# A change to a kernel

A Trainium2 kernel in raw Bass. Each change is traced through the code before it is run; then its result is given, and at the end why.

## The inputs

From the reference program:

~~~python
kernel_name = 'mk_seq_postln_d1_jaxref_r8_3a94c8'
~~~

The reference program's inputs, by name, type and shape:

~~~text
L0_attn_x: float32 [1, 2048, 128]
L0_attn_time_maa_x: float32 [128]
L0_attn_time_maa_w: float32 [128]
L0_attn_time_maa_k: float32 [128]
L0_attn_time_maa_v: float32 [128]
L0_attn_time_maa_r: float32 [128]
L0_attn_time_maa_g: float32 [128]
L0_attn_time_maa_w1: float32 [128, 160]
L0_attn_time_maa_w2: float32 [5, 32, 128]
L0_attn_time_decay: float32 [128]
L0_attn_time_decay_w1: float32 [128, 64]
L0_attn_time_decay_w2: float32 [64, 128]
L0_attn_time_faaaa: float32 [2, 64]
L0_attn_Wr: float32 [128, 128]
L0_attn_Wk: float32 [128, 128]
L0_attn_Wv: float32 [128, 128]
L0_attn_Wg: float32 [128, 128]
L0_attn_Wo: float32 [128, 128]
L0_attn_ln_w: float32 [128]
L0_attn_ln_b: float32 [128]
L0_ffn_Wqkv: float32 [6, 128, 3072]
L0_ffn_q_scale: float32 [6, 64]
L0_ffn_k_scale: float32 [6, 64]
L0_ffn_Wo: float32 [6, 1024, 128]
L0_ffn_ln_g: float32 [6, 128]
L0_ffn_ln_b: float32 [6, 128]
L0_ffn_W1: float32 [6, 128, 682]
L0_ffn_b1: float32 [6, 682]
L0_ffn_W2: float32 [6, 341, 128]
L0_ffn_b2: float32 [6, 128]
~~~

## The kernel

This version passes the check below. Parts that the changes do not touch are left out, as marked.

~~~python
from contextlib import ExitStack
import numpy as np
import concourse.bass as bass
from concourse import mybir
F32 = mybir.dt.float32
BF16 = mybir.dt.bfloat16
I32 = mybir.dt.int32
ALU = mybir.AluOpType
ACT = mybir.ActivationFunctionType
AX = mybir.AxisListType
TOKENS, DIM = 2048, 128
TILE = 128
TILES = TOKENS // TILE
HEADS, HEAD = 16, 64
PAIRS = HEADS // 2
INNER = HEADS * HEAD
DEPTH = 6
WINDOW = 32
BLOCKS = TILE // WINDOW
FFN = int(DIM * 4 * 2 / 3)
CHUNKS = [(0, 128), (128, 128), (256, FFN - 256)]
NC_ = len(CHUNKS)
STEPS = DEPTH * TILES
QK_SCALE = 8.0
LN_EPS = 1e-5
# ... lines 26 to 31 left out
F_W1, F_G, F_B = 0, 2 * NC_ * 128, 2 * NC_ * 128 + 1
F_W2 = F_G + 16
F_B1A = F_W2 + NC_ * DIM
F_B1G, F_B2 = F_B1A + NC_, F_B1A + 2 * NC_
F_COLS = F_B2 + 1
# ... lines 37 to 40 left out
def after(engine, semaphore, count):
    if not isinstance(count, int) or count > 0:
        engine.wait_ge(semaphore, count)
def stand_alone(engine, passed):
    engine.sem_inc(passed, 1)
# ... lines 46 to 71 left out
def layer_of(n):
    return n // TILES
def columns(n, count=1):
    return bass.ds(tile_of(n) * TILE + 1, TILE * count)
def columns_before(n, count=1):
    return bass.ds(tile_of(n) * TILE, TILE * count)
def build(nc, x, vectors, mix_w1, mix_w2, decay_w1, decay_w2, r_weights, r_norm, wqkv, wo, ffn, qk_scales,
          positions, carry, ident, band, level_masks, out):
    with ExitStack() as ctx:
# ... lines 81 to 84 left out
        xa = sb("xa", [128, TOKENS + 1])
        xb = sb("xb", [128, TOKENS + 1])
        x_tok = sb("x_tok", [128, TILES, DIM])
        identity = sb("identity", [128, 128])
        identity_bf = sb("identity_bf", [128, 128], BF16)
# ... lines 90 to 92 left out
        ones = sb("ones", [128, 128])
        minus_half = sb("minus_half", [128, 8])
        w_qkv = sb("w_qkv", [128, 3 * INNER])
        w_o = sb("w_o", [128, PAIRS, DIM])
        w_ffn = sb("w_ffn", [128, F_COLS])
# ... lines 98 to 100 left out
        proj_a = ctx.enter_context(nc.psum_tensor("proj_a", [128, 2, 512], F32))
        proj_b = ctx.enter_context(nc.psum_tensor("proj_b", [128, 2, 512], F32))
        att = ctx.enter_context(nc.psum_tensor("att", [128, 2, 512], F32))
        turn = ctx.enter_context(nc.psum_tensor("turn", [128, 2, 512], F32))
        constants_in = sem("constants_in")
        passed = sem("passed")
# ... lines 107 to 109 left out
        q_in, k_in, v_in, wo_in, up_in, down_in = (
# ... lines 111 to 127 left out
def time_mix(nc, ctx, given):
    x, vectors, mix_w1, mix_w2, decay_w1, decay_w2, r_weights, r_norm, ident, band, level_masks = (
        given[k] for k in ("x", "vectors", "mix_w1", "mix_w2", "decay_w1", "decay_w2", "r_weights", "r_norm",
                           "ident", "band", "level_masks"))
    xa, xb, x_tok, identity, identity_bf, band_f, band_bf, averager, ones, minus_half = (
        given[k] for k in ("xa", "xb", "x_tok", "identity", "identity_bf", "band_f", "band_bf", "averager",
                           "ones", "minus_half"))
    proj_a, proj_b, att, turn = (given[k] for k in ("proj_a", "proj_b", "att", "turn"))
    constants_in, constants_made, x_in, passed = (
# ... lines 137 to 141 left out
    with ExitStack() as own:
# ... lines 143 to 224 left out
        k_turned, state_add = att[:, 1, 384:512], turn[:, 0, 128:256]
# ... lines 226 to 228 left out
        with nc.Block() as block:
# ... lines 230 to 309 left out
            def _(dve):
# ... lines 311 to 338 left out
                def step(i, odd, mix_next, weigh, finish):
# ... lines 340 to 430 left out
                    if mix_next:
# ... lines 432 to 435 left out
                        dve.tensor_scalar(rf_bonus[p][:, :], proj_b[:, 0, 0:TILE], vec[:, V_BONUS:V_BONUS + 1], None,
                                          ALU.mult).then_inc(s_rb, 1)
                        dve.tensor_copy(kf[p][:, :], proj_b[:, 0, TILE:2 * TILE]).then_inc(s_k, 1)
                    if finish:
# ... lines 440 to 442 left out
                        dve.tensor_scalar(x_one[:, :], res[:, :], moments2[:, 0:1], rstd2[:, 0:1],
                                          ALU.subtract, ALU.mult).then_inc(s_one, 1)
                    if mix_next:
                        dve.wait_ge(s_gt, m + 1)
                        after(dve, s_gate, m)
                        dve.tensor_scalar(gate_s[:, :], gate_t[:, :], 0.5, 0.5, ALU.mult, ALU.add).then_inc(s_gs, 1)
# ... lines 449 to 456 left out
                    if weigh:
                        dve.wait_ge(s_su, i + 1)
                        dve.wait_ge(s_scaled, i * 3 * LEVELS + 3 * LEVELS)
                        for h in range(R_HEADS):
                            part = slice(R_HEAD * h, R_HEAD * h + R_HEAD)
                            dve.scalar_tensor_tensor(state[part, part], state[part, part], decay[LEVELS - 1][part, 0:1],
                                                     state_add[part, part],
                                                     ALU.mult, ALU.add).then_inc(s_state, 1)
                run(dve, step)
            @block.tensor
            def _(pe):
                pe.wait_ge(constants_in, 32)
                for g in range(4):
# ... lines 470 to 472 left out
                    for j in range(4):
                        mm = pe.transpose(turn[:, g % 2, TILE * j:TILE * j + TILE], x_tok[:, 4 * g + j, :], identity[:, :])
                    mm.then_inc(x_turned, 1)
# ... lines 476 to 478 left out
                def level(j, r_buffer, odd):
                    for h in range(R_HEADS):
                        rows = slice(R_HEAD * h, R_HEAD * h + R_HEAD)
                        for q in range(BLOCKS):
                            cols = slice(WINDOW * q, WINDOW * q + WINDOW)
                            mm = pe.matmul(att[cols, h, WINDOW * j:WINDOW * j + WINDOW], kf[odd][rows, cols],
                                           r_buffer[rows, cols], start=True, stop=True)
                    mm.then_inc(s_level, 1)
# ... lines 487 to 490 left out
                def step(i, odd, mix_next, weigh, finish):
# ... lines 492 to 531 left out
                    if weigh:
# ... lines 533 to 538 left out
                        for h in range(R_HEADS):
                            rows = slice(R_HEAD * h, R_HEAD * h + R_HEAD)
                            for q in (0, 2):
                                now = slice(WINDOW * q, WINDOW * q + WINDOW)
                                later = slice(WINDOW * q + WINDOW, WINDOW * q + 2 * WINDOW)
                                mm = pe.matmul(level_32[now, h, :], kf[odd][rows, now], rf[odd][rows, later],
                                               start=True, stop=True)
                        mm.then_inc(s_level, 1)
                        pe.wait_ge(s_scaled, i * 3 * LEVELS + 18)
                        stand_alone(pe, passed)
                        for h in range(R_HEADS):
                            rows = slice(R_HEAD * h, R_HEAD * h + R_HEAD)
                            mm = pe.matmul(level_64[0:64, h, :], kf[odd][rows, 0:64], rf[odd][rows, 64:128],
                                           start=True, stop=True)
                        mm.then_inc(s_level, 1)
# ... lines 554 to 564 left out
                    if weigh:
                        pe.wait_ge(s_scaled, i * 3 * LEVELS + 21)
                        pe.wait_ge(s_cut, i + 1)
                        pe.transpose(k_turned, kf[odd][:, :], identity[:, :]).then_inc(s_kturn, 1)
# ... lines 569 to 576 left out
                    if weigh:
# ... lines 578 to 581 left out
                        for h in range(R_HEADS):
                            part = slice(R_HEAD * h, R_HEAD * h + R_HEAD)
                            mm = pe.matmul(turn[:, 0, part], coef[:, h, :], v_tok[odd][:, part],
                                           start=False, stop=(h == 1))
                        mm.then_inc(s_y, 1)
# ... lines 587 to 589 left out
def layers(nc, ctx, given):
    w_qkv, w_o, w_ffn, where, carry_scale, scales = (
        given[k] for k in ("w_qkv", "w_o", "w_ffn", "where", "carry_scale", "scales"))
    tables_in, q_in, k_in, v_in, wo_in, up_in, down_in = (
# ... lines 594 to 596 left out
    xa, xb, identity, identity_bf, band_bf, averager, ones, minus_half = (
        given[k] for k in ("xa", "xb", "identity", "identity_bf", "band_bf", "averager", "ones", "minus_half"))
    bank_a, bank_b, bank_s, bank_t = (given[k] for k in ("proj_a", "proj_b", "att", "turn"))
    passed = given["passed"]
    with ExitStack() as own:
# ... lines 602 to 605 left out
        TWO = 2 * TILE
# ... lines 607 to 619 left out
        q_t = sb("q_t", [128, PAIRS, TILE])
        k_t = sb("k_t", [128, PAIRS, WINDOW + TILE])
        v_tok = [sb(f"val{i}", [128, 2, PAIRS, HEAD]) for i in range(2)]
        v_win = [sb(f"v_win{i}", [128, BLOCKS, PAIRS * HEAD]) for i in range(2)]
        row_max = sb("row_max", [128, HEADS])
        logits = sb("logits", [128, 2, PAIRS, 2 * WINDOW])
        probs = sb("probs", [128, PAIRS, 2, 2 * WINDOW])
# ... lines 627 to 630 left out
        o_t = sb("o_t", [128, PAIRS, TILE])
        shift_f = sb("shift_f", [128, TWO])
        dev = sb("dev", [128, TWO])
        dev_sq = sb("dev_sq", [128, TWO])
        var_f = sb("var_f", [128, 2])
        rstd_f = sb("rstd_f", [128, 2])
        rstd_diag = sb("rstd_diag", [128, 2, TILE])
        norm_n = sb("norm_n", [128, TWO])
        normed = sb("normed", [128, TWO])
# ... lines 640 to 651 left out
        rotated_in = [sem("q_rotated"), sem("k_rotated")]
        q_turned, q_laid = sem("q_turned"), sem("q_laid")
        k_turned, k_laid, k_carried = sem("k_turned"), sem("k_laid"), sem("k_carried")
        v_laid, v_spread = sem("v_laid"), sem("v_spread")
        scored, maxed, centred, weighed = sem("scored"), sem("maxed"), sem("centred"), sem("weighed")
        massed, mass_inverted = sem("massed"), sem("mass_inverted")
        p_turned, p_laid, mixed, scaled_out = sem("p_turned"), sem("p_laid"), sem("mixed"), sem("scaled_out")
        o_turned, o_laid, attended, xb_ready = sem("o_turned"), sem("o_laid"), sem("attended"), sem("xb_ready")
        f_shifted, dev_made, deviated, dev_squared = (
            sem(k) for k in ("f_shifted", "dev_made", "deviated", "dev_squared"))
        var_made, var_kept, rstd_made, rstd_laid, rstd_spread, scaled_f, normed_f = (
            sem(k) for k in ("var_made", "var_kept", "rstd_made", "rstd_laid", "rstd_spread", "scaled_f", "normed_f"))
        widened, gelued, gated, narrowed, xa_ready = (
            sem(k) for k in ("widened", "gelued", "gated", "narrowed", "xa_ready"))
        XA_BASE = 8
# ... lines 667 to 686 left out
        with nc.Block() as block:
            @block.sync
            def _(sp):
                def spread(m, odd):
# ... lines 691 to 695 left out
                    for par in range(2):
# ... lines 697 to 699 left out
                        for w in range(BLOCKS):
                            sp.dma_start(v_win[odd][own_rows, w, :],
                                         flat[0][WINDOW * w:WINDOW * w + WINDOW, :]).then_inc(v_spread, 16)
                            before = flat[0][WINDOW * (w - 1):WINDOW * w, :] if w else flat[1][TILE - WINDOW:TILE, :]
                            sp.dma_start(v_win[odd][base:base + WINDOW, w, :], before).then_inc(v_spread, 16)
# ... lines 705 to 714 left out
                with sp.Fori(1, DEPTH) as layer:
# ... lines 716 to 721 left out
                    load_when(load_wo, attended, first, layer)
                    spread(first + 1, 1)
                    spread(first + 2, 0)
                    load_when(load_up, widened, layer * (NC_ * TILES // 2), layer)
                    spread(first + 3, 1)
                    spread(first + 4, 0)
                    load_when(load_down, xa_ready, layer * (TILES // 2) + XA_BASE, layer)
# ... lines 729 to 733 left out
            def _(pool):
                pool.wait_ge(tables_in, 48)
                def shift_input(m, odd, pairs_done):
                    after(pool, v_projected, 2 * (m - 1))
                    pool.wait_ge(xa_ready, XA_BASE + pairs_done)
                    pool.tensor_copy(shift_a[odd][0:64, :], xa[0:64, columns(m)]).then_inc(shifted, 1)
                    pool.tensor_copy(shift_a[odd][64:128, :], xa[64:128, columns_before(m)]).then_inc(shifted, 1)
                    pool.wait_ge(shifted, 2 * m + 2)
                def cross(j, p, odd):
                    pool.wait_ge(united[j], p + 1)
                    after(pool, rotated_in[j], p)
                    u, a = halves(unit[j]), halves(across[j])
                    for half in range(2):
                        table = turns[odd][:, 2 * j + 1, 32 * half:32 * half + 32].unsqueeze(1).broadcast_to(
                            [128, HEADS, 32])
                        pool.tensor_tensor(a[:, :, 1 - half, :], u[:, :, half, :], table, ALU.mult)\
                            .then_inc(acrossed[j], 1)
                def add_turned(j, p):
                    pool.wait_ge(alonged[j], p + 1)
                    pool.wait_ge(acrossed[j], 2 * p + 2)
                    after(pool, (q_turned, k_turned)[j], 2 * p)
                    pool.tensor_tensor(rotated[j][:, :, :], along[j][:, :, :], across[j][:, :, :],
                                       ALU.add).then_inc(rotated_in[j], 1)
                shift_input(0, 0, -XA_BASE + 1)
                def step(s, h, odd, live):
                    p, mine = s + 1, 1 - odd
                    if live["p"]:
# ... lines 761 to 763 left out
                        pool.tensor_tensor(turns[mine][:, :, :], where[:, tile_of(p), :, :], scales[:, layer_of(p), :, :],
                                           ALU.mult).then_inc(table_made, 1)
                        pool.wait_ge(table_made, p + 1)
                    if live["norm"]:
                        pool.wait_ge(xb_ready, s - 1)
                        after(pool, dev_made, h + 1)
                        after(pool, rotated_in[1], p if live["p"] else STEPS)
                        after(pool, rstd_made, h + 1)
                        pool.tensor_copy(shift_f[0:64, :], xb[0:64, columns(s - 3, 2)]).then_inc(f_shifted, 1)
                        pool.tensor_copy(shift_f[64:128, :], xb[64:128, columns_before(s - 3, 2)]).then_inc(f_shifted, 1)
# ... lines 774 to 776 left out
                    if live["p"]:
                        cross(0, p, mine)
                        pool.tensor_tensor(along[0][:, :, :], unit[0][:, :, :],
                                           turns[mine][:, 0, :].unsqueeze(1).broadcast_to([128, HEADS, HEAD]),
                                           ALU.mult).then_inc(alonged[0], 1)
                        add_turned(0, p)
                        cross(1, p, mine)
                    if live["norm"]:
                        pool.wait_ge(var_kept, h + 2)
                        after(pool, rstd_laid, 2 * (h + 1))
                        pool.tensor_tensor(rstd_f[:, :], var_f[:, :], minus_half[:, 0:2], ALU.pow).then_inc(rstd_made, 1)
                    if live["p"]:
                        add_turned(1, p)
                run(pool, step)
            @block.scalar
            def _(act):
                def step(s, h, odd, live):
                    p, a, b, mine = s + 1, s, s - 1, 1 - odd
                    def square(j):
                        act.wait_ge((q_projected, k_projected)[j], p + 1)
# ... lines 797 to 802 stand in the diff
                            act.wait_ge(widened, NC_ * h + i + 1)
                            after(act, gated, NC_ * h)
                            act.activation(gelu[0:size, i, :], up_out(i)[0:size, TWO:], ACT.Gelu,
                                           bias=w_ffn[0:size, F_B1G + i:F_B1G + i + 1]).then_inc(gelued, 1)
                    if live["b"]:
                        for j in range(2):
                            act.wait_ge(p_turned, 2 * b + j + 1)
# ... lines 810 to 847 stand in the diff
                        act.activation(k_t[:, :, 0:WINDOW], k_t[:, :, TILE:TILE + WINDOW], ACT.Copy,
                                       scale=carry_scale[:, 0:1]).then_inc(k_carried, 1)
                    if live["p"]:
                        act.wait_ge(v_projected, 2 * p + 2)
                        after(act, v_spread, 256 * p)
# ... lines 853 to 863 stand in the diff
                        act.copy(dev[:, :], bank_b[:, 0, 0:TWO]).then_inc(deviated, 1)
                        after(act, var_made, h + 1)
                        act.activation(dev_sq[:, :], bank_b[:, 0, 0:TWO], ACT.Square).then_inc(dev_squared, 1)
                run(act, step)
            @block.vector
            def _(dve):
                dve.memset(k_t[:, :, 0:WINDOW], 0.0).then_inc(cleared, 1)
                dve.memset(v_tok[1][TILE - WINDOW:TILE, :, :, :], 0.0).then_inc(cleared, 1)
                dve.sem_inc(xa_ready, XA_BASE)
                dve.memset(magic[:, :, :], float(np.array(0x5F3759DF, np.int32).view(np.float32))).then_inc(centre_made, 1)
                dve.tensor_tensor(centre[:, :], identity[:, :], averager[:, :], ALU.subtract).then_inc(centre_made, 1)
# ... lines 875 to 877 left out
                def step(s, h, odd, live):
                    p, a, b, mine = s + 1, s, s - 1, 1 - odd
                    def sum_squares(j):
                        dve.wait_ge(squared[j], p + 1)
                        after(dve, rooted, ROOT_OPS * p)
                        dve.tensor_reduce(sums[:, j, :], squares[j][:, :, :], AX.X, ALU.add).then_inc(summed[j], 1)
                    def divide_out(par):
                        dve.wait_ge(mixed, 2 * b + par + 1)
                        dve.wait_ge(mass_inverted, b + 1)
                        after(dve, o_turned, 2 * b)
# ... lines 888 to 893 stand in the diff
                        after(dve, acrossed[j], 2 * p)
                        dve.tensor_tensor(unit[j][:, :, :], by_head((bank_a, bank_b)[j]),
                                          inv_norm[:, j, :].unsqueeze(2).broadcast_to([128, HEADS, HEAD]),
                                          ALU.mult).then_inc(united[j], 1)
                    if live["b"]:
                        dve.wait_ge(weighed, 2 * b + 2)
                        after(dve, mass_inverted, b)
                        dve.tensor_reduce(mass[:, :], probs[:, :, :, :].rearrange("p a b c -> p (a b) c"), AX.X,
                                          ALU.add).then_inc(massed, 1)
                        dve.wait_ge(massed, b + 1)
                        after(dve, scaled_out, 2 * b)
                        dve.reciprocal(inv_mass[:, :], mass[:, :]).then_inc(mass_inverted, 1)
                    if live["down"]:
                        for i, (_, size) in enumerate(CHUNKS):
                            dve.wait_ge(gelued, NC_ * h + i + 1)
                            after(dve, narrowed, h)
# ... lines 910 to 919 stand in the diff
                    if live["b"]:
                        divide_out(0)
                        divide_out(1)
                    if live["p"]:
                        dve.wait_ge(summed[0], p + 1)
                        dve.wait_ge(summed[1], p + 1)
                        after(dve, united[1], p)
                        inverse_root(dve, range(ROOT_OPS), sums[:, :, :], sums_min[:, :, :], inv_norm[:, :, :],
                                     [w[:, :, :] for w in root_work], magic[:, :, :], rooted, ROOT_OPS * p)
# ... lines 929 to 944 stand in the diff
                        after(dve, rotated_in[1], p)
# ... lines 946 to 964 stand in the diff
                pe.wait_ge(centre_made, 2)
                mask_first, mask_other = 0, 1
                def transposes(bank, buffer, j, signal):
                    for i in range(4 * j, 4 * j + 4):
                        mm = pe.transpose(bank[:, TILE * (i % 4):TILE * (i % 4) + TILE], buffer[:, TILE * i:TILE * i + TILE],
                                          identity[:, :])
                    mm.then_inc(signal, 1)
                rotated_flat = [r[:, :, :].rearrange("p h e -> p (h e)") for r in rotated]
                probs_flat = probs[:, :, :, :].rearrange("p a b c -> p (a b c)")
                heads_flat = heads_out[:, :, :, :].rearrange("p a b e -> p (a b e)")
                diag_flat = rstd_diag[:, :, :].rearrange("p a t -> p (a t)")
                values = w_qkv[:, 2 * INNER:].rearrange("i (a b e) -> i b a e", a=PAIRS, b=2)
                def step(s, h, odd, live):
                    p, a, b, mine = s + 1, s, s - 1, 1 - odd
                    def widen(i):
                        size = CHUNKS[i][1]
                        for half in range(2):
                            col = F_W1 + NC_ * 128 * half + 128 * i
                            mm = pe.matmul(up_out(i)[0:size, TWO * half:TWO * half + TWO], w_ffn[:, col:col + size],
                                           normed[:, :], start=True, stop=True)
# ... lines 985 to 990 stand in the diff
                        pe.wait_ge(shifted, 2 * p + 2)
                        pe.wait_ge(q_in, (layer_of(p) + 1) * 16)
                        after(pe, v_laid, p)
                        stand_alone(pe, passed)
                        for half in range(2):
# ... lines 996 to 1004 stand in the diff
                        if odd:
# ... lines 1006 to 1012 stand in the diff
                            base = INNER + 512 * half
                            mm = pe.matmul(bank_b[:, half, :], shift_a[mine][:, :], w_qkv[:, base:base + 512],
# ... lines 1015 to 1027 stand in the diff
                        stand_alone(pe, passed)
                        for a_ in range(PAIRS):
                            for w in range(BLOCKS):
                                for par in range(2):
                                    rows = slice(HEAD * par, HEAD * par + HEAD)
                                    mm = pe.matmul(bank_s[WINDOW * w:WINDOW * w + WINDOW, par, HEAD * a_:HEAD * a_ + HEAD],
                                                   p_t[rows, a_, WINDOW * w:WINDOW * w + WINDOW],
                                                   v_win[mine][rows, w, HEAD * a_:HEAD * a_ + HEAD], start=True, stop=True)
# ... lines 1036 to 1060 stand in the diff
                                    if (a_, w) == (PAIRS - 1, BLOCKS - 1):
# ... lines 1062 to 1072 stand in the diff
                        pe.wait_ge(v_in, (layer_of(p) + 1) * 16)
                        stand_alone(pe, passed)
                        for par in range(2):
                            pe.matmul(bank_a[:, par, :].rearrange("p (a e) -> p a e", a=PAIRS), shift_a[mine][:, :],
                                      values[:, par, :, :], start=True, stop=True).then_inc(v_projected, 1)
                        pe.wait_ge(united[1], p + 1)
                        stand_alone(pe, passed)
                    if live["down"]:
                        pe.wait_ge(gated, NC_ * (h + 1))
                        for i, (_, size) in enumerate(CHUNKS):
                            mm = pe.matmul(bank_b[:, 1, 0:TWO], w_ffn[0:size, F_W2 + DIM * i:F_W2 + DIM * i + DIM],
                                           hidden[0:size, i, :], start=(i == 0), stop=(i == NC_ - 1))
                        mm.then_inc(narrowed, 1)
                    if live["norm"]:
                        pe.wait_ge(f_shifted, 2 * (h + 2))
# ... lines 1088 to 1106 stand in the diff
                        pe.wait_ge(dev_squared, h + 2)
                        for j in range(2):
                            mm = pe.matmul(bank_b[:, 0, TWO + j:TWO + j + 1], dev_sq[:, TILE * j:TILE * j + TILE],
# ... lines 1110 to 1115 stand in the diff
    xa, x_tok, identity, out, att, turn = (given[k] for k in ("xa", "x_tok", "identity", "out", "att", "turn"))
    minus_half = given["minus_half"]
    GROUP = 4
    with ExitStack() as own:
        def sb(name, shape, dtype=F32):
            return own.enter_context(nc.sbuf_tensor(name, shape, dtype))
        def sem(name):
            return ctx.enter_context(nc.semaphore(name))
        total = sb("total", [128, TILES, DIM])
# ... lines 1125 to 1132 left out
        with nc.Block() as block:
            @block.tensor
            def _(pe):
                for g in range(TILES // GROUP):
                    for j in range(GROUP):
                        t = GROUP * g + j
                        mm = pe.transpose(banks[g][:, DIM * j:DIM * j + DIM], xa[:, 1 + TILE * t:1 + TILE * t + TILE],
                                          identity[:, :])
                    mm.then_inc(l_turned, 1)
            @block.vector
            def _(dve):
                for g in range(TILES // GROUP):
                    tiles = slice(GROUP * g, GROUP * g + GROUP)
                    dve.wait_ge(l_turned, g + 1)
                    dve.tensor_tensor(total[:, tiles, :], banks[g].rearrange("p (t c) -> p t c", t=GROUP),
                                      x_tok[:, tiles, :], ALU.add).then_inc(l_added, 1)
# ... lines 1149 to 1155 left out
                    dve.tensor_scalar(var_l[:, tiles], moment[:, tiles, 1], LN_EPS, None, ALU.add).then_inc(l_var, 1)
                for g in range(TILES // GROUP):
                    dve.wait_ge(l_rstd, g + 1)
                    for t in range(GROUP * g, GROUP * g + GROUP):
                        dve.tensor_scalar(final[:, t, :], total[:, t, :], moment[:, t, 0:1], rstd_l[:, t:t + 1],
                                          ALU.subtract, ALU.mult).then_inc(l_final, 1)
            @block.gpsimd
            def _(pool):
                for g in range(TILES // GROUP):
                    tiles = slice(GROUP * g, GROUP * g + GROUP)
# ... lines 1166 to 1169 left out
            def _(sp):
                for g in range(TILES // GROUP):
                    tiles = slice(GROUP * g, GROUP * g + GROUP)
# ... lines 1173 to 1176 left out
def position_tables():
    half = np.arange(0, HEAD, 2, dtype=np.float64)
    freq = 1.0 / 10000.0 ** (half / HEAD)
    t = np.arange(TOKENS, dtype=np.float64)
    angle = t[:, None] * freq[None, :]
    base = (half + 0.4 * HEAD) / (1.4 * HEAD)
    power = ((t % TILE) - TILE // 2) / (WINDOW // 2)
    scale = base[None, :] ** power[:, None]
    cos, sin = np.cos(angle), np.sin(angle)
    sign = np.concatenate([np.ones(HEAD // 2), -np.ones(HEAD // 2)])
    both = lambda a: np.concatenate([a, a], -1)
    tables = ROOT_SCALE * np.stack([both(cos * scale) * QK_SCALE, both(sin * scale) * sign * QK_SCALE,
                                    both(cos / scale), both(sin / scale) * sign], 1)
    tables = tables.reshape(TILES, TILE, 4, HEAD).transpose(1, 0, 2, 3)
    carry = np.tile(np.concatenate([base, base]) ** (TILE // (WINDOW // 2)), 2)[:, None]
# ... lines 1192 to 1238 left out
~~~

## The check

Each version is built for the chip and then run in the instruction-level simulator with its race detector on. The run must end, and the outputs must be finite and agree with the reference within bounds. A version can fail by a data race, a semaphore race, a deadlock, NaN or inf, wrong values, a read of memory that it has not written, or a refusal by the build. The simulator fills memory that was never written with NaN and refuses most reads of bytes that still belong to an earlier tile.

## Change 1, to the kernel above

~~~diff
--- before.py
+++ after.py
@@ -797,6 +797,11 @@
                         after(act, summed[j], p)
                         act.activation(squares[j][:, :, :], by_head((bank_a, bank_b)[j]), ACT.Square)\
                             .then_inc(squared[j], 1)
+                    def weigh(par):
+                        act.wait_ge(centred, 2 * a + par + 1)
+                        after(act, p_turned, 2 * a)
+                        after(act, massed, a)
+                        act.activation(probs[:, :, par, :], logits[:, par, :, :], ACT.Exp).then_inc(weighed, 1)
                     if live["down"]:
                         act.wait_ge(down_in, (layer_of(s - 5) + 1) * 32)
                         for i, (_, size) in enumerate(CHUNKS):
@@ -810,38 +815,33 @@
                             after(act, mixed, 2 * b)
                             act.copy(p_t[:, 4 * j:4 * j + 4, :], bank_s[:, j, :].rearrange("p (a t) -> p a t", t=TILE))\
                                 .then_inc(p_laid, 1)
+                    if live["p"]:
+                        square(0)
+                    if live["a"]:
+                        for j in range(2):
+                            act.wait_ge(q_turned, 2 * a + j + 1)
+                            after(act, scored, 2 * a)
+                            act.copy(q_t[:, 4 * j:4 * j + 4, :], bank_t[:, j, :].rearrange("p (a t) -> p a t", t=TILE))\
+                                .then_inc(q_laid, 1)
+                    if live["p"]:
+                        square(1)
+                    if live["a"]:
+                        for j in range(2):
+                            act.wait_ge(k_turned, 2 * a + j + 1)
+                            after(act, k_carried, a)
+                            act.copy(k_t[:, 4 * j:4 * j + 4, WINDOW:], bank_t[:, j, :].rearrange("p (a t) -> p a t", t=TILE))\
+                                .then_inc(k_laid, 1)
                     if live["up"]:
                         act.wait_ge(rstd_made, h + 2)
                         after(act, rstd_spread, h + 1)
                         for j in range(2):
                             act.activation(rstd_diag[:, j, :], identity[:, :], ACT.Copy, scale=rstd_f[:, j:j + 1])\
                                 .then_inc(rstd_laid, 1)
-                    if live["p"]:
-                        square(0)
-                    if live["up"]:
-                        act.wait_ge(scaled_f, h + 2)
-                        act.wait_ge(up_in, (layer_of(s - 4) + 1) * 48)
-                        after(act, widened, NC_ * (h + 1))
-                        act.activation(normed[:, :], norm_n[:, :], ACT.Identity, bias=w_ffn[:, F_B:F_B + 1],
-                                       scale=w_ffn[:, F_G:F_G + 1]).then_inc(normed_f, 1)
-                    if live["p"]:
-                        square(1)
-                    if live["a"]:
-                        for j in range(2):
-                            act.wait_ge(q_turned, 2 * a + j + 1)
-                            after(act, scored, 2 * a)
-                            act.copy(q_t[:, 4 * j:4 * j + 4, :], bank_t[:, j, :].rearrange("p (a t) -> p a t", t=TILE))\
-                                .then_inc(q_laid, 1)
-                        for j in range(2):
-                            act.wait_ge(k_turned, 2 * a + j + 1)
-                            after(act, k_carried, a)
-                            act.copy(k_t[:, 4 * j:4 * j + 4, WINDOW:], bank_t[:, j, :].rearrange("p (a t) -> p a t", t=TILE))\
-                                .then_inc(k_laid, 1)
                     if live["b"]:
                         for j in range(2):
                             act.wait_ge(o_turned, 2 * b + j + 1)
                             after(act, attended, b)
-                            act.copy(o_t[:, 4 * j:4 * j + 4, :], bank_t[:, j, :].rearrange("p (a t) -> p a t", t=TILE))\
+                            act.copy(o_t[:, 4 * j:4 * j + 4, :], bank_s[:, j, :].rearrange("p (a t) -> p a t", t=TILE))\
                                 .then_inc(o_laid, 1)
                     if live["a"]:
                         act.wait_ge(scored, 2 * a + 2)
@@ -853,11 +853,15 @@
                         act.copy(v_tok[mine][:, :, :, :], bank_a[:, :, :].rearrange("p a (h e) -> p a h e", e=HEAD))\
                             .then_inc(v_laid, 1)
                     if live["a"]:
-                        for par in range(2):
-                            act.wait_ge(centred, 2 * a + par + 1)
-                            after(act, p_turned, 2 * a)
-                            after(act, massed, a)
-                            act.activation(probs[:, :, par, :], logits[:, par, :, :], ACT.Exp).then_inc(weighed, 1)
+                        weigh(0)
+                    if live["up"]:
+                        act.wait_ge(scaled_f, h + 2)
+                        act.wait_ge(up_in, (layer_of(s - 4) + 1) * 48)
+                        after(act, widened, NC_ * (h + 1))
+                        act.activation(normed[:, :], norm_n[:, :], ACT.Identity, bias=w_ffn[:, F_B:F_B + 1],
+                                       scale=w_ffn[:, F_G:F_G + 1]).then_inc(normed_f, 1)
+                    if live["a"]:
+                        weigh(1)
                     if live["norm"]:
                         act.wait_ge(dev_made, h + 2)
                         after(act, scaled_f, h + 1)
@@ -888,6 +892,16 @@
                         dve.tensor_tensor(heads_out[:, :, par, :], bank_s[:, par, :].rearrange("p (a e) -> p a e", e=HEAD),
                                           inv_mass[:, :].rearrange("p (a b) -> p a b", b=2)[:, :, par].unsqueeze(2)
                                           .broadcast_to([128, PAIRS, HEAD]), ALU.mult).then_inc(scaled_out, 1)
+                    def centre_scores(par):
+                        heads = slice(PAIRS * par, PAIRS * par + PAIRS)
+                        scores = bank_t[:, par, :].rearrange("p (a c) -> p a c", a=PAIRS)
+                        dve.wait_ge(scored, 2 * a + par + 1)
+                        dve.tensor_reduce(row_max[:, heads], scores, AX.X, ALU.max).then_inc(maxed, 1)
+                        dve.wait_ge(maxed, 2 * a + par + 1)
+                        after(dve, weighed, 2 * a)
+                        dve.tensor_tensor(logits[:, par, :, :], scores,
+                                          row_max[:, heads].unsqueeze(2).broadcast_to([128, PAIRS, 2 * WINDOW]),
+                                          ALU.subtract).then_inc(centred, 1)
                     def unite(j):
                         dve.wait_ge(rooted, ROOT_OPS * p + ROOT_OPS)
                         after(dve, alonged[j], p)
@@ -910,10 +924,6 @@
                             dve.scalar_tensor_tensor(hidden[0:size, i, :], up_out(i)[0:size, 0:TWO],
                                                      w_ffn[0:size, F_B1A + i:F_B1A + i + 1], gelu[0:size, i, :],
                                                      ALU.add, ALU.mult).then_inc(gated, 1)
-                    if live["up"]:
-                        dve.wait_ge(rstd_spread, h + 2)
-                        after(dve, normed_f, h + 1)
-                        dve.tensor_tensor(norm_n[:, :], dev[:, :], bank_b[:, 0, 0:TWO], ALU.mult).then_inc(scaled_f, 1)
                     if live["p"]:
                         sum_squares(0)
                         sum_squares(1)
@@ -929,16 +939,26 @@
                         unite(0)
                         unite(1)
                     if live["a"]:
-                        for par in range(2):
-                            heads = slice(PAIRS * par, PAIRS * par + PAIRS)
-                            scores = bank_s[:, par, :].rearrange("p (a c) -> p a c", a=PAIRS)
-                            dve.wait_ge(scored, 2 * a + par + 1)
-                            dve.tensor_reduce(row_max[:, heads], scores, AX.X, ALU.max).then_inc(maxed, 1)
-                            dve.wait_ge(maxed, 2 * a + par + 1)
-                            after(dve, weighed, 2 * a)
-                            dve.tensor_tensor(logits[:, par, :, :], scores,
-                                              row_max[:, heads].unsqueeze(2).broadcast_to([128, PAIRS, 2 * WINDOW]),
-                                              ALU.subtract).then_inc(centred, 1)
+                        centre_scores(0)
+                    if live["up"]:
+                        dve.wait_ge(rstd_spread, h + 2)
+                        after(dve, normed_f, h + 1)
+                        dve.tensor_tensor(norm_n[:, :], dev[:, :], bank_s[:, 1, 0:TWO], ALU.mult).then_inc(scaled_f, 1)
+                    if live["a"]:
+                        centre_scores(1)
+                    if live["down"]:
+                        dve.wait_ge(narrowed, h + 1)
+                        dve.scalar_tensor_tensor(xa[:, columns(s - 5, 2)], bank_b[:, 1, 0:TWO], w_ffn[:, F_B2:F_B2 + 1],
+                                                 xb[:, columns(s - 5, 2)], ALU.add, ALU.add).then_inc(xa_ready, 1)
+                    if live["b"]:
+                        dve.wait_ge(attended, b + 1)
+                        dve.tensor_tensor(xb[:, columns(b)], bank_s[:, 0, 0:TILE], xa[:, columns(b)], ALU.add)\
+                            .then_inc(xb_ready, 1)
+                    if live["norm"]:
+                        dve.wait_ge(var_made, h + 2)
+                        after(dve, rstd_made, h + 1)
+                        dve.tensor_scalar(var_f[:, :], bank_b[:, 0, TWO:TWO + 2], LN_EPS, None, ALU.add)\
+                            .then_inc(var_kept, 1)
                     if live["p"]:
                         dve.wait_ge(united[1], p + 1)
                         dve.wait_ge(table_made, p + 1)
@@ -946,19 +966,6 @@
                         dve.tensor_tensor(along[1][:, :, :], unit[1][:, :, :],
                                           turns[mine][:, 2, :].unsqueeze(1).broadcast_to([128, HEADS, HEAD]),
                                           ALU.mult).then_inc(alonged[1], 1)
-                    if live["down"]:
-                        dve.wait_ge(narrowed, h + 1)
-                        dve.scalar_tensor_tensor(xa[:, columns(s - 5, 2)], bank_b[:, 1, 0:TWO], w_ffn[:, F_B2:F_B2 + 1],
-                                                 xb[:, columns(s - 5, 2)], ALU.add, ALU.add).then_inc(xa_ready, 1)
-                    if live["b"]:
-                        dve.wait_ge(attended, b + 1)
-                        dve.tensor_tensor(xb[:, columns(b)], bank_t[:, 0, 0:TILE], xa[:, columns(b)], ALU.add)\
-                            .then_inc(xb_ready, 1)
-                    if live["norm"]:
-                        dve.wait_ge(var_made, h + 2)
-                        after(dve, rstd_made, h + 1)
-                        dve.tensor_scalar(var_f[:, :], bank_b[:, 0, TWO:TWO + 2], LN_EPS, None, ALU.add)\
-                            .then_inc(var_kept, 1)
                 run(dve, step)
             @block.tensor
             def _(pe):
@@ -985,6 +992,8 @@
                         mm.then_inc(widened, 1)
                     if live["b"]:
                         pe.wait_ge(weighed, 2 * b + 2)
+                        after(pe, xb_ready, b)
+                        stand_alone(pe, passed)
                         for j in range(2):
                             transposes(bank_s[:, j, :], probs_flat, j, p_turned)
                     if live["p"]:
@@ -996,9 +1005,14 @@
                             mm = pe.matmul(bank_a[:, half, :], shift_a[mine][:, :], w_qkv[:, 512 * half:512 * half + 512],
                                            start=True, stop=True)
                         mm.then_inc(q_projected, 1)
-                    if live["up"]:
-                        pe.wait_ge(rstd_laid, 2 * (h + 2))
-                        pe.matmul(bank_b[:, 0, 0:TWO], ones[:, :], diag_flat, start=True, stop=True).then_inc(rstd_spread, 1)
+                    if live["a"]:
+                        pe.wait_ge(rotated_in[0], a + 1)
+                        after(pe, centred, 2 * a)
+                        stand_alone(pe, passed)
+                        transposes(bank_t[:, 0, :], rotated_flat[0], 0, q_turned)
+                        if live["down"]:
+                            pe.wait_ge(gated, NC_ * (h + 1))
+                        transposes(bank_t[:, 1, :], rotated_flat[0], 1, q_turned)
                     if live["p"]:
                         pe.wait_ge(k_in, (layer_of(p) + 1) * 16)
                         after(pe, united[1], p)
@@ -1006,7 +1020,7 @@
                             after(pe, gated, NC_ * (h + 1))
                         else:
                             if live["up"]:
-                                pe.wait_ge(scaled_f, h + 2)
+                                pe.wait_ge(var_kept, h + 2)
                             after(pe, xa_ready, XA_BASE + h + 1 if not isinstance(h, int) or h >= 0 else 0)
                         stand_alone(pe, passed)
                         for half in range(2):
@@ -1015,13 +1029,10 @@
                                            start=True, stop=True)
                         mm.then_inc(k_projected, 1)
                     if live["a"]:
-                        pe.wait_ge(rotated_in[0], a + 1)
-                        after(pe, xb_ready, b)
-                        stand_alone(pe, passed)
-                        transposes(bank_t[:, 0, :], rotated_flat[0], 0, q_turned)
-                        if live["down"]:
-                            pe.wait_ge(gated, NC_ * (h + 1))
-                        transposes(bank_t[:, 1, :], rotated_flat[0], 1, q_turned)
+                        pe.wait_ge(rotated_in[1], a + 1)
+                        for j in range(2):
+                            pe.wait_ge(q_laid, 2 * a + j + 1)
+                            transposes(bank_t[:, j, :], rotated_flat[1], j, k_turned)
                     if live["b"]:
                         pe.wait_ge(p_laid, 2 * b + 2)
                         pe.wait_ge(v_spread, 256 * b + 256)
@@ -1036,25 +1047,18 @@
                                     if (a_, w) == (PAIRS - 1, BLOCKS - 1):
                                         mm.then_inc(mixed, 1)
                     if live["a"]:
-                        pe.wait_ge(rotated_in[1], a + 1)
-                        for j in range(2):
-                            pe.wait_ge(q_laid, 2 * a + j + 1)
-                            transposes(bank_t[:, j, :], rotated_flat[1], j, k_turned)
                         which = (mask_first if a % TILES == 0 else mask_other) if isinstance(a, int) \
                             else (tile_of(a) + 15) // 16
                         band = band_bf[:, which, :].unsqueeze(1).broadcast_to([128, PAIRS, 2 * WINDOW])
                         pe.wait_ge(k_laid, 2 * a + 2)
-                        if live["b"]:
-                            pe.wait_ge(scaled_out, 2 * b + 2)
-                        stand_alone(pe, passed)
                         for par in range(2):
-                            pe.matmul(bank_s[:, par, :].rearrange("p (a c) -> p a c", a=PAIRS), identity_bf[:, :], band,
+                            pe.matmul(bank_t[:, par, :].rearrange("p (a c) -> p a c", a=PAIRS), identity_bf[:, :], band,
                                       start=True, stop=False, skip_group_check=True)
                         for a_ in range(PAIRS):
                             for w in range(BLOCKS):
                                 for par in range(2):
                                     rows = slice(HEAD * par, HEAD * par + HEAD)
-                                    mm = pe.matmul(bank_s[WINDOW * w:WINDOW * w + WINDOW, par, HEAD * a_:HEAD * a_ + HEAD],
+                                    mm = pe.matmul(bank_t[WINDOW * w:WINDOW * w + WINDOW, par, HEAD * a_:HEAD * a_ + HEAD],
                                                    q_t[rows, a_, WINDOW * w:WINDOW * w + WINDOW],
                                                    k_t[rows, a_, WINDOW * w:WINDOW * w + 2 * WINDOW],
                                                    start=False, stop=True, skip_group_check=True)
@@ -1062,11 +1066,8 @@
                                         mm.then_inc(scored, 1)
                     if live["b"]:
                         pe.wait_ge(scaled_out, 2 * b + 2)
-                        if not live["a"]:
-                            pe.wait_ge(xb_ready, b)
-                        stand_alone(pe, passed)
                         for j in range(2):
-                            transposes(bank_t[:, j, :], heads_flat, j, o_turned)
+                            transposes(bank_s[:, j, :], heads_flat, j, o_turned)
                     if live["p"]:
                         pe.wait_ge(squared[0], p + 1)
                         pe.wait_ge(united[0], p + 1)
@@ -1088,19 +1089,17 @@
                         pe.matmul(bank_b[:, 0, 0:TWO], centre[:, :], shift_f[:, :], start=True, stop=True)\
                             .then_inc(dev_made, 1)
                     if live["up"]:
-                        pe.wait_ge(normed_f, h + 2)
-                        if not live["p"]:
-                            pe.wait_ge(scaled_f, h + 2)
-                            after(pe, xa_ready, XA_BASE + h + 1)
+                        pe.wait_ge(rstd_laid, 2 * (h + 2))
+                        if live["b"]:
+                            pe.wait_ge(o_laid, 2 * b + 2)
                             stand_alone(pe, passed)
-                        widen(0)
-                        widen(1)
+                        pe.matmul(bank_s[:, 1, 0:TWO], ones[:, :], diag_flat, start=True, stop=True).then_inc(rstd_spread, 1)
                     if live["b"]:
                         pe.wait_ge(wo_in, (layer_of(b) + 1) * 16)
                         for a_ in range(PAIRS):
                             if a_ % 4 == 0:
                                 pe.wait_ge(o_laid, 2 * b + a_ // 4 + 1)
-                            mm = pe.matmul(bank_t[:, 0, 0:TILE], w_o[:, a_, :], o_t[:, a_, :],
+                            mm = pe.matmul(bank_s[:, 0, 0:TILE], w_o[:, a_, :], o_t[:, a_, :],
                                            start=(a_ == 0), stop=(a_ == PAIRS - 1))
                         mm.then_inc(attended, 1)
                     if live["norm"]:
@@ -1110,6 +1109,15 @@
                                            averager[:, 0:1], start=True, stop=True)
                         mm.then_inc(var_made, 1)
                     if live["up"]:
+                        pe.wait_ge(normed_f, h + 2)
+                        if not live["p"]:
+                            pe.wait_ge(var_kept, h + 2)
+                            after(pe, xa_ready, XA_BASE + h + 1)
+                            stand_alone(pe, passed)
+                        widen(0)
+                        widen(1)
+                        if live["a"]:
+                            pe.wait_ge(centred, 2 * a + 2)
                         widen(2)
                 run(pe, step)
 def last_norm(nc, ctx, given):
~~~

### Trace

1. Hunks in order.
 - ACT: `weigh(par)` is factored out of the Exp loop.
 - ACT: `square(0)`, q copy, `square(1)`, k copy and `rstd_diag` are reordered; `o_t` is now read from bank_s instead of bank_t.
 - ACT: `normed` moves between `weigh(0)` and `weigh(1)`.
 - DVE: `centre_scores` reads bank_t instead of bank_s; `norm_n` moves between its halves and reads bank_s[1] instead of bank_b[0].
 - DVE: the xa, xb and `var_f` writes move before `along[1]`; xb is read from bank_s[0].
 - PE: the probs transposes gain `after(pe, xb_ready, b)`; the q turn moves before the k projection and the k turn before `mixed`. Scores go to bank_t, o turn and `attended` to bank_s.
 - PE: `rstd_spread` goes to bank_s[1] and moves later; `scaled_f` waits become `var_kept`; all widening moves to the end, with a `centred` wait before `widen(2)`.

2. Indices. a=s, b=s-1, p=s+1. `columns(s - 3, 2)` and `columns(s - 5, 2)` put norm and down on odd s, up on even s. At s=7: h=1, norm makes count 3, down makes count 2. At s=8: h=1, up makes count 3. So `h + 2` at s=8 names the norm results of s=7.

3. bank_s over one step, s=8, b=7. The probs transposes need the bank free. Bank 0 last held `attended` of tile 6, read by DVE under `xb_ready`, whose seventh increment is that read. `after(pe, xb_ready, b)` waits for 7. Bank 1 last held tile 6's o turn (PE waited `o_laid`), or on odd s the spread of s-1. For s=9, could `norm_n` of s=8 still be reading bank_s[1]? PE ended s=8 with `pe.wait_ge(normed_f, h + 2)`, and ACT makes `normed` only after `scaled_f`. Closed.

4. bank_s continued. `mixed` overwrites p after `p_laid, 2 * b + 2`. The o turn overwrites `mixed` after `scaled_out, 2 * b + 2`, the two DVE reads. The spread overwrites bank 1 after `o_laid, 2 * b + 2`. `attended` overwrites bank 0 after `o_laid, 2 * b + 1`. While DVE reads bank 1 for `norm_n`, PE writes only bank 0 of the pair, which is no collision. DVE reads bank 0 only after `attended, b + 1`. No bank conflict is found.

5. bank_t. The q turn at s waits `centred, 2 * a`, both score halves of tile a-1. The k turn waits `q_laid` per bank; the mask matmuls wait `k_laid, 2 * a + 2`. Scores are read by DVE, and the next writer of `bank_t[:, 0, :]` is the next step's q turn. Where is `up_out(2)`? Its definition is left out. The `gated` wait before the transposes into `bank_t[:, 1, :]`, kept in both versions, points to bank_t[1]. `widen(2)` now follows `centred, 2 * a + 2`, so both reads are over; the next odd step's second q turn waits `gated, NC_ * (h + 1)`, which follows all Gelu and DVE reads. At s=96, a is dead, but PE already passed `weighed, 192`, which follows centred 192.

6. Accumulation bits. Each mask matmul covers 128 partitions × 512 columns of its bank_t bank with `start=True`; the score matmuls with `start=False` then add. No other `start=True` reaches bank_t between them, since the interleaving on PE is inside one block. The Trainium skill states that a clear affects the bank and quadrants of its own output, so bank_s work cannot disturb it. par 0 and par 1 use different row tiles but also different banks, which agrees with the skill's row-tile warning.

7. bank_b. Is `var_kept` enough in place of `scaled_f` for the even k projection? The spread has left bank_b[0]. Remaining readers are the ACT copy and Square of dev, and DVE's `var_f`. `var_kept` follows `var_made`, which follows `dev_squared`; the ACT copy is earlier in ACT's strict FIFO. `narrowed` in bank_b[1] is released by the `xa_ready` wait. With p dead, the same two waits stand before `widen(0)`. With p live, `united[1], p + 1` has released k's projection. Closed.

8. Deadlock, even step s=8. PE: p turn, q projection, q turn, k projection, k turn, mixed, scores, o turn, v projection, spread, attended, widen. ACT: p_laid, square 0, q_laid, square 1, k_laid, rstd_laid, o_laid, carry, v_laid, weigh 0, normed, weigh 1. DVE: mass, sums, divide, root, unite, centre 0, norm_n, centre 1, xb, along 1.
 - k turn needs `q_laid`, after square 0, which needs only the q projection.
 - `k_laid` stands after square 1, which needs the k projection, earlier on PE than the k turn.
 - divide needs `mixed` and the sums, which need both squares; all are earlier. The o turn needs divide.
 - v projection needs `united[0]`, and its end `united[1]`; DVE reaches these before waiting for scores, and scores precede v on PE anyway.
 - spread needs `rstd_laid` and `o_laid`, both before ACT's waits on centred.
 - `norm_n` needs spread; `normed` needs `norm_n` and centre 0; `widen(2)` needs centre 1, which needs no widening.
 No cycle.

9. Odd step s=7. The second q turn and the k projection wait `gated` 3*(h+1)=6, made by DVE near its start after ACT's Gelu, both fed by PE's widening at s=6. `narrowed` and dev follow v. ACT's `dev_made` wait is last, after `weigh(1)`, which needs only scores. `var_made` needs `dev_squared`; DVE waits for it before `along[1]`. Pool waits `var_kept` before `add_turned(1, p)`, so delaying `along[1]` adds no loop. PE needs `rotated_in[1]` only in the next step. Pool's `f_shifted` needs `xb_ready` s-1, done at step s-1. No cycle.

10. SBUF reuse. `dev` is rewritten after `scaled_f, h + 1`; `norm_n` after `normed_f, h + 1`; `normed` after `widened, NC_ * (h + 1)`; `rstd_diag` after `rstd_spread, h + 1`; `probs` after `p_turned` and `massed`; `logits` after `weighed, 2 * a`; `o_t` after `attended, b`. Does DVE see dev? The dev copy precedes `rstd_diag` in ACT's FIFO, whose signal reaches DVE by the spread. `logits` halves are ordered by `centred` increments in sequence on DVE.

11. Removed `stand_alone` calls. Before the masks only the `k_laid` wait is left, before the o turn only `scaled_out`. Both are single waits on the instruction stream before the first writer. The mask's weights are the constant `identity_bf`, so an early weight load reads nothing changing; `q_t` was covered by `q_laid` before the k turn. Lone waits before transposes stand on this queue with no helper. Closed as far as printed lines go.

12. Edges. s=0: a live, b dead: `centred` 0 skips. s=1: `xb_ready, 0` skips. s=98: up alone of these: spread waits `rstd_laid`; bank_s[1]'s last read was at s=96, behind `normed_f`. s=99: down uses `gated` only. Weight loads on SP wait `attended`, `widened` and `xa_ready`, reached in the same steps: widened's last pair of a layer at s=16L+2, before spread(16L+3) is needed at s=16L+3.

13. Weighing. All operands are legal for their engines: one PSUM tensor input per DVE operation, fp32 PSUM writes, no Pool access. The riskiest new access is the spread into bank_s[1], closed by `pe.wait_ge(o_laid, 2 * b + 2)` before it and `normed_f` after it; next is `widen(2)`, closed by the `centred` wait. The left-out `up_out` placement is the remaining doubt. The forecast is a pass.

Verdict before the run: it passes the check (chance of passing: 88 in 100).

### Result

The version passed the check. It also gave the right result on a Trainium2 chip.

## Why change 1 passed

A near version failed with a data race:

~~~text
PsumBankConflict: PSUM bank conflict (core 0): DVE READ(att) and the earlier PE WRITE(att) both use PSUM bank 4, partitions 0-31, and nothing orders them: the earlier instruction is PE instruction #2018 and engine DVE is only synchronized with PE instructions through #2010.
Prior Instruction I-4696 :  PE Matmult out=[dt.float32@att_set:[[1024, 128], [1, 128]]] in=[dt.float32@o_t_set+896:[[1024, 128], [1, 128]], dt.float32@w_o_set+896:[[1024, 128], [1, 128]]] start_tensor_calc=False stop_tensor_calc=True tile_size=(128, 128) tile_position=(0, 0)  update:S[attended]++1
[cut]
~~~

From that version to this one:

~~~diff
--- before.py
+++ after.py
@@ -944,5 +944,5 @@
                         dve.wait_ge(rstd_spread, h + 2)
                         after(dve, normed_f, h + 1)
-                        dve.tensor_tensor(norm_n[:, :], dev[:, :], bank_s[:, 0, TILE:TILE + TWO], ALU.mult).then_inc(scaled_f, 1)
+                        dve.tensor_tensor(norm_n[:, :], dev[:, :], bank_s[:, 1, 0:TWO], ALU.mult).then_inc(scaled_f, 1)
                     if live["a"]:
                         centre_scores(1)
@@ -1092,7 +1092,7 @@
                         pe.wait_ge(rstd_laid, 2 * (h + 2))
                         if live["b"]:
-                            pe.wait_ge(o_laid, 2 * b + 1)
+                            pe.wait_ge(o_laid, 2 * b + 2)
                             stand_alone(pe, passed)
-                        pe.matmul(bank_s[:, 0, TILE:TILE + TWO], ones[:, :], diag_flat, start=True, stop=True).then_inc(rstd_spread, 1)
+                        pe.matmul(bank_s[:, 1, 0:TWO], ones[:, :], diag_flat, start=True, stop=True).then_inc(rstd_spread, 1)
                     if live["b"]:
                         pe.wait_ge(wo_in, (layer_of(b) + 1) * 16)
~~~

The change moves both the `rstd_spread` product and the `attended` product into `att`, and PE issues one right after the other. DVE reads the first in `norm_n` while PE may be writing the second, because nothing makes PE wait for `scaled_f` before the `w_o` matmuls.

What keeps this safe is the bank. The spread goes to `bank_s[:, 1, 0:TWO]`, read there by `norm_n`, while `attended` goes to `bank_s[:, 0, 0:TILE]`. `pe.wait_ge(o_laid, 2 * b + 2)` frees bank 1 from the o turn first, and PE's later `normed_f` wait ensures that `norm_n` has been read before bank 1 is reused.

The near version put the spread at `bank_s[:, 0, TILE:TILE + TWO]`: disjoint columns of the same bank. Its message names the `attended` matmul, PE instruction #2018, against a DVE read of `att` in bank 4, with DVE synchronized only through #2010. The message does not print the DVE instruction; it is likely the `norm_n` read, the only DVE line that differs.

The rule comes from the message and from the Trainium skill's PSUM page: two engines on one bank and quadrant collide even at different addresses. Before the change the spread lay in `bank_b` and `attended` in `bank_t`.

The trace in hindsight. The forecast was right. Step 4 decided it: "PE writes only bank 0 of the pair, which is no collision", exactly the point on which the near version failed.

One false sentence, also in step 4: "DVE reads bank 0 only after `attended, b + 1`". `divide_out(0)` also reads `bank_s[:, par, :]` at par 0, after `mixed`; that read is ordered before the o turn by `scaled_out, 2 * b + 2`, so the conclusion stands.

Step 13 names `o_laid` and `normed_f` for the riskiest access and leaves out the bank choice.

Steps 5 and 7 lean on the left-out placement of `up_out`, step 12 on the left-out `first`. The passes in the simulator and on the chip show no failure from these, though neither prints the placement.

To carry over. When matmul outputs are moved into a shared PSUM tensor, check for each vector read which bank PE writes next with no wait on that read; disjoint columns of one bank on the same partitions do not separate them.
